# A change to a kernel

A Trainium2 kernel in raw Bass. Each change is traced through the code before it is run; then its result is given, and at the end why.

## The inputs

From the reference program:

~~~python
kernel_name = 'mk_adj_resnorm_d4_adj_r2_41ba8f'
~~~

The reference program's inputs, by name, type and shape:

~~~text
x: float32 [32, 256, 256]
adj: int32 [32, 256, 256]
L0_gnn_w: float32 [256, 256]
L0_gnn_a1: float32 [256, 1]
L0_gnn_a2: float32 [256, 1]
L1_gnn_attn_w: float32 [3, 512]
L1_gnn_attn_b: float32 [3]
L1_gnn_W1: float32 [3, 256, 1024]
L1_gnn_b1: float32 [3, 1024]
L1_gnn_W2: float32 [3, 1024, 256]
L1_gnn_b2: float32 [3, 256]
L1_gnn_g1: float32 [3, 256]
L1_gnn_beta1: float32 [3, 256]
L1_gnn_g2: float32 [3, 256]
L1_gnn_beta2: float32 [3, 256]
L2_gnn_attn_w_src: float32 [256]
L2_gnn_attn_w_dst: float32 [256]
L2_gnn_attn_b: float32 [1]
L3_gnn_W: float32 [256, 256]
L3_gnn_a: float32 [512, 1]
~~~

## The kernel

This version passes the check below. Parts that the changes do not touch are left out, as marked.

~~~python
import concourse.bass as bass
from concourse import mybir
from contextlib import ExitStack
F32 = mybir.dt.float32
F32R = mybir.dt.float32r
I32 = mybir.dt.int32
I8 = mybir.dt.int8
ALU = mybir.AluOpType
ACT = mybir.ActivationFunctionType
P = 128
GRAPHS, N, D = 32, 256, 256
PAIRS = GRAPHS // 2
T = 2 * N // P
KT = D // P
TOK = 2 * N
LAYERS, FF = 3, 1024
FT = FF // P
BLOCKS = 6
UNITS = BLOCKS * PAIRS
FFN = (1, 2, 3)
PROJ = (0, 5)
TOPK = 5
ALPHA = (0.1, 0.2, 0.2, 0.2, 0.2, 0.2)
EPS = 1e-5
BIG = 2.0 ** 64
FFN0 = FFN[0] * PAIRS
LAST = UNITS - PAIRS
V_ATT, V_B1, V_G1, V_BETA1, V_SRC, V_DST, V_ROWS = 0, 12, 36, 42, 48, 50, 52
def graph_stack(nc, x, adj, w0, a0_src, a0_dst, attn_w, attn_b, w1, b1, w2, b2, g1, beta1, g2, beta2,
# ... lines 30 to 33 left out
    x_outer = nc.dram_tensor("x_outer", (P, PAIRS * T, D), F32, kind="Internal").ap()
    w_split = nc.dram_tensor("w_split", (LAYERS, 4, P, KT * FF), F32, kind="Internal").ap()
    ctx = ExitStack()
    with ctx:
        def sb(name, shape, dt=F32):
            return ctx.enter_context(nc.sbuf_tensor(name, shape, dt))
        def sem(name):
            return ctx.enter_context(nc.semaphore(name))
# ... lines 42 to 48 left out
        a_rows = sb("a_rows", [P, 2, D])
        wa = sb("wa", [P, 2, 2, KT])
        dst_rep = sb("dst_rep", [P, 2, KT, P])
        vec_rows = sb("vec_rows", [V_ROWS, P])
        vec = sb("vec", [P, V_ROWS])
        score_b = sb("score_b", [P, BLOCKS])
# ... lines 55 to 57 left out
        x_front = sb("x_front", [P, T, D])
        x_mix = sb("x_mix", [P, T, D])
        xT = sb("xT", [P, KT, TOK])
        adj_mask = sb("adj_mask", [P, T, N], I8)
        loop_mask = sb("loop_mask", [P, T, N], I8)
        masked = sb("masked", [P, T, N])
# ... lines 64 to 67 left out
        h_hi = sb("h_hi", [P, KT, TOK], F32R)
        h_lo = sb("h_lo", [P, KT, TOK], F32R)
        h_res = sb("h_res", [P, T, D])
        act = sb("act", [P, 2, TOK])
        act_hi = sb("act_hi", [P, 4, TOK], F32R)
        act_lo = sb("act_lo", [P, 4, TOK], F32R)
        y2 = sb("y2", [P, T, D])
        s_col = sb("s_col", [P, T])
        row_max = sb("row_max", [P, T])
        z_max = sb("z_max", [P, T])
        m_col = sb("m_col", [P, T])
        exp_bias = sb("exp_bias", [P, 2, T])
        row_sum = sb("row_sum", [P, T])
        inv_sum = sb("inv_sum", [P, T])
# ... lines 82 to 88 left out
        hT = attn[:, :, :].rearrange("p (u a) n -> p u (a n)", u=KT)
# ... lines 90 to 92 left out
        bank = [ctx.enter_context(nc.psum_tensor(f"bank{i}", [P, 512], F32)) for i in range(8)]
        TR = bank[0:2]
        ACC = bank[2:4]
        HID = bank[4:8]
        MIXB, S_BANK, D_BANK = HID[0:2], HID[2], HID[3]
# ... lines 98 to 103 left out
        w1_in = sem("w1_in")
        w2_in = sem("w2_in")
        ident_ready = sem("ident_ready")
        vec_mm = sem("vec_mm")
        vec_ready = sem("vec_ready")
        wa_ready = sem("wa_ready")
        prep_ready = sem("prep_ready")
        bb_ready = sem("bb_ready")
        xs_in = sem("xs_in")
        xm_in = sem("xm_in")
        mask_in = sem("mask_in")
        adj_loaded = sem("adj_loaded")
        mask_made = sem("mask_made")
# ... lines 117 to 122 left out
        out_saved = sem("out_saved")
        x_turned = sem("x_turned")
        xT_ready = sem("xT_ready")
        scored = sem("scored")
        projected = sem("projected")
        values_ready = sem("values_ready")
        s_ready = sem("s_ready")
        max_ready = sem("max_ready")
        z_ready = sem("z_ready")
        m_ready = sem("m_ready")
        bias_ready = sem("bias_ready")
        exps_done = sem("exps_done")
        weights_made = sem("weights_made")
        inv_ready = sem("inv_ready")
        top_step = sem("top_step")
        attn_ready = sem("attn_ready")
# ... lines 139 to 152 left out
        hT_ready = sem("hT_ready")
        h_hi_ready = sem("h_hi_ready")
        h_ready = sem("h_ready")
        res_scaled = sem("res_scaled")
        res_ready = sem("res_ready")
        hid_done = sem("hid_done")
# ... lines 159 to 166 left out
        taken = sem("taken")
        block = ctx.enter_context(nc.Block())
        def rows(pair):
            return bass.ds(pair * T, T)
        def words(w):
            return w[:, :, :].rearrange("p k f -> p (k f)").bitcast(F32)
        def columns(b, which):
            if b in PROJ:
                return wa[:, PROJ.index(b), which, :]
            if b in FFN:
                c = V_ATT + ((b - 1) * 2 + which) * KT
                return vec[:, c:c + KT]
            c = V_DST if which else V_SRC
            return vec[:, c:c + KT]
        def proj_unit(g, b):
            return g if b == 0 else g - LAST + PAIRS
        def y_store(g, b):
            return g - {0: 0, 4: 3 * PAIRS, 5: 3 * PAIRS}[b]
        def drive(eng, step):
            def of(g):
                return int(g // PAIRS) if 0 <= g < UNITS else None
            def straight(k):
                step(k, of(k - 1), of(k), of(k + 1), of(k + 2))
            for k in (-2, -1):
                straight(k)
            for b in range(BLOCKS):
                first = 3 if b == 0 else 1
                for p in range(first):
                    straight(b * PAIRS + p)
                with eng.Fori(first, PAIRS - 3) as p:
                    step(p + b * PAIRS, b, b, b, b)
                for p in range(PAIRS - 3, PAIRS):
                    straight(b * PAIRS + p)
        def known(g, least=1):
            return not isinstance(g, int) or g >= least
        @block.sync
        def _(sp):
            ld = nc.allow_non_contiguous_dma(reason="small constants")
            ld.__enter__()
            sp.dma_start(x_front[:, :, :], x_t[:, 0:T, :]).then_inc(xs_in, 16)
            for base, src in ((V_ATT, attn_w.rearrange("l (r q) -> (l r) q", q=P)),
                              (V_B1, b1.rearrange("l (r q) -> (l r) q", q=P)),
# ... lines 209 to 212 left out
                sp.dma_start(vec_rows[base:base + src.shape[0], :], src).then_inc(consts_in, 16)
            sp.dma_start(score_b[:, 1:4], attn_b.unsqueeze(0).to_broadcast([P, LAYERS])).then_inc(consts_in, 16)
            sp.dma_start(score_b[:, 4:5], l2_b.unsqueeze(0).to_broadcast([P, 1])).then_inc(consts_in, 16)
            for i, src in enumerate((g1, beta1, g2, beta2)):
                for l in range(LAYERS):
                    sp.dma_start(norm_w[:, l, i, :], src[l:l + 1, :].to_broadcast([P, D])).then_inc(consts_in, 16)
            for l in range(LAYERS):
                sp.dma_start(y[:, l, :], b2[l:l + 1, :].to_broadcast([P, D])).then_inc(consts_in, 16)
            sp.dma_start(w_proj[:, :, :], w0.rearrange("(t p) n -> p t n", p=P)).then_inc(wproj_in, 16)
            for i, src in enumerate((a0_src, a0_dst)):
                sp.dma_start(a_rows[:, i, :], src.rearrange("n o -> o n").to_broadcast([P, D])).then_inc(wproj_in, 16)
            n = 0
            for l in reversed(range(LAYERS)):
# ... lines 226 to 232 left out
                    sp.dma_start(view, src).then_inc(chunk_in[n % 2], 16)
                    n += 1
                if l:
                    sp.wait_ge(chunk_split, n)
                    for i, part in enumerate((w1_hi, w1_lo, w2_hi, w2_lo)):
                        sp.dma_start(w_split[l, i], words(part)).then_inc(split_saved, 16)
            ld.__exit__(None, None, None)
            def load_mask(g, b):
                if known(g):
                    sp.wait_ge(max_ready, g)
                if b == 1 and isinstance(g, int):
                    sp.wait_ge(loops_made, min(g, PAIRS))
                sp.wait_ge(edges_saved, 16 * (g - b * PAIRS + 1))
                sp.sem_inc(taken, 1)
                sp.dma_start(adj_mask[:, :, :], edges[:, rows(g - b * PAIRS), :]).then_inc(mask_in, 16)
            def load_adj(g, b):
                a = proj_unit(g, b)
                if known(a):
                    sp.wait_ge(mask_made, a)
                if b == TOPK and isinstance(g, int):
                    sp.wait_ge(act_split, FT * 3 * PAIRS)
                sp.sem_inc(taken, 1)
                sp.dma_start(adj_in, adj_t[:, rows(g - b * PAIRS), :]).then_inc(adj_loaded, 16)
            def load_x(g, b, dst, done):
                if b - 1 in FFN:
                    sp.wait_ge(y2_saved, (g - PAIRS - FFN0 + 1) * 16)
                elif b > 0:
                    sp.wait_ge(y_saved, (y_store(g - PAIRS, b - 1) + 1) * 16)
                sp.sem_inc(taken, 1)
                src = x_t if b == 0 else state
                sp.dma_start(dst[:, :, :], src[:, rows(g - b * PAIRS), :]).then_inc(done, 16)
            def step(k, prev, cur, mid, front):
                if front in PROJ:
                    load_adj(k + 2, front)
                elif front is not None:
                    load_mask(k + 2, front)
                if prev in FFN:
                    if prev == FFN[-1]:
                        sp.wait_ge(normed[2], k - 1 - FFN[-1] * PAIRS + 1)
                    else:
                        sp.wait_ge(x_ready, k - 1 - FFN0 + 1)
                    sp.sem_inc(taken, 1)
                    sp.dma_start(state[:, rows(k - 1 - prev * PAIRS), :], y2[:, :, :]).then_inc(y2_saved, 16)
                if cur == FFN[-1]:
                    if known(k, FFN[-1] * PAIRS + 1):
# ... lines 278 to 282 left out
                if isinstance(k, int) and cur in FFN and k % PAIRS == 0 and cur != FFN[0]:
                    l = cur - 1
                    sp.wait_ge(ff_done, FT * (k - FFN0))
                    sp.dma_start(words(w2_hi), w_split[l, 2]).then_inc(w2_in, 16)
                    sp.dma_start(words(w2_lo), w_split[l, 3]).then_inc(w2_in, 16)
                if isinstance(k, int) and cur in FFN and k % PAIRS == PAIRS - 1 and cur != FFN[-1]:
                    l = cur
                    sp.wait_ge(split_saved, 16 * 4 * (LAYERS - 1))
                    sp.wait_ge(hid_done, FT * (k - FFN0 + 1))
                    sp.dma_start(words(w1_hi), w_split[l, 0]).then_inc(w1_in, 16)
                    sp.dma_start(words(w1_lo), w_split[l, 1]).then_inc(w1_in, 16)
                if isinstance(k, int) and k == 2 * PAIRS:
                    sp.wait_ge(projected, PAIRS)
                    sp.wait_ge(wa_ready, 2)
                    sp.dma_start(w_proj[:, :, :], w3.rearrange("(t p) n -> p t n", p=P)).then_inc(wproj_in, 16)
                    sp.dma_start(a_rows[:, :, :], a3.rearrange("(h n) o -> o h n", h=2).to_broadcast([P, 2, D]))\
                      .then_inc(wproj_in, 16)
                ahead = (k + 3) // PAIRS if isinstance(k, int) else front
                if ahead is not None and (not isinstance(k, int) or k + 3 < UNITS):
                    sp.wait_ge(x_turned, 2 * (k + 3))
                    load_x(k + 3, ahead, x_front, xs_in)
                if cur not in FFN and mid is not None:
                    if cur is not None:
                        sp.wait_ge(y_ready, k + 1)
                        sp.sem_inc(taken, 1)
                    load_x(k + 1, mid, x_mix, xm_in)
                if cur is not None and cur not in FFN:
# ... lines 310 to 319 left out
                    sp.wait_ge(loops_made, k + 2)
                    sp.sem_inc(taken, 1)
                    sp.dma_start(edges[:, rows(k + 1), :], loop_mask[:, :, :]).then_inc(edges_saved, 16)
                if mid in FFN and front is not None:
                    sp.wait_ge(y_ready, k + 2)
                    load_x(k + 2, front, x_mix, xm_in)
            drive(sp, step)
            sp.wait_ge(out_saved, 16 * PAIRS)
            sp.wait_ge(outer_saved, 16 * PAIRS)
        @block.gpsimd
        def _(pool):
            pool.memset(neg_half[:, :], -0.5)
            pool.memset(ident[:, :], 0.0).then_inc(ident_ready, 1)
            pool.wait_ge(ident_ready, 1)
            pool.affine_select(out=ident[:, :], in_=ident[:, :], compare_op=ALU.not_equal, fill=1.0, base=0,
                               pattern=[[-1, P]], channel_multiplier=1).then_inc(ident_ready, 1)
            pool.wait_ge(ident_ready, 2)
            pool.wait_ge(consts_in, 16 * (8 + 5 * LAYERS))
            pool.tensor_tensor(norm_w[:, :, 1, :], norm_w[:, :, 1, :], y[:, 0:LAYERS, :], ALU.add).then_inc(bb_ready, 1)
            pool.wait_ge(bb_ready, 1)
            def rsqrt(i, n):
                pool.wait_ge(var_ready[i], n + 1)
                pool.tensor_tensor(rstd[i][:, :], var_eps[i][:, :], neg_half[:, :], ALU.pow).then_inc(rstd_ready[i], 1)
            def wide(l, i):
                return norm_w[:, l:l + 1, i, :].to_broadcast([P, T, D])
            def step(k, prev, cur, mid, front):
                if mid == 0:
                    g = k + 1
                    pool.wait_ge(mask_made, g + 1)
                    if known(g):
                        pool.wait_ge(edges_saved, 16 * g)
                    pool.sem_inc(taken, 1)
                    pool.affine_select(out=loop_mask[:, :, :].rearrange("p (b i) j -> p b i j", b=2),
                                       in_=adj_mask[:, :, :].rearrange("p (b i) j -> p b i j", b=2),
                                       compare_op=ALU.not_equal, fill=0.0, base=0,
                                       pattern=[[0, 2], [P, KT], [-1, N]], channel_multiplier=1)\
                        .then_inc(loops_made, 1)
                if prev in FFN:
                    rsqrt(1, k - 1 - FFN0)
                if cur in FFN:
                    f = k - FFN0
                    pool.wait_ge(normed[0], k + 1)
                    if known(f):
                        pool.wait_ge(y2_ready, f)
                    pool.tensor_tensor(h_res[:, :, :], y[:, :, :], wide(cur - 1, 0), ALU.mult).then_inc(res_scaled, 1)
                    pool.wait_ge(res_scaled, f + 1)
                    pool.tensor_tensor(h_res[:, :, :], h_res[:, :, :], wide(cur - 1, 1), ALU.add).then_inc(res_ready, 1)
                if prev in FFN:
                    f = k - 1 - FFN0
                    pool.wait_ge(normed[1], f + 1)
                    pool.tensor_tensor(y2[:, :, :], y2[:, :, :], wide(prev - 1, 2), ALU.mult).then_inc(x_scaled, 1)
                    pool.wait_ge(x_scaled, f + 1)
                    pool.tensor_tensor(y2[:, :, :], y2[:, :, :], wide(prev - 1, 3), ALU.add).then_inc(x_ready, 1)
                    if prev == FFN[-1]:
                        n = k - 1 - prev * PAIRS
                        pool.wait_ge(x_ready, f + 1)
                        pool.wait_ge(saved_in, 16 * (n + 1))
                        pool.tensor_tensor(y2[:, :, :], y2[:, :, :], x_saved[:, :, :], ALU.add).then_inc(outer_added, 1)
                if cur is not None and cur not in FFN:
                    rsqrt(0, k)
                if mid in FFN:
                    rsqrt(0, k + 1)
                if prev == FFN[-1]:
                    rsqrt(2, k - 1 - prev * PAIRS)
            drive(pool, step)
        @block.scalar
        def _(act_e):
            act_e.wait_ge(vec_ready, 1)
            def gelu(k, cur, ft):
                f = k - FFN0
                act_e.wait_ge(hid_done, FT * f + ft + 1)
                if ft >= 2 or known(f):
                    act_e.wait_ge(act_split, FT * f + ft - 1)
                c = V_B1 + (cur - 1) * FT + ft
                act_e.activation(act[:, ft % 2, :], HID[ft % 4][:, :], ACT.Gelu, bias=vec[:, c:c + 1])\
                    .then_inc(act_ready, 1)
            def exps(g, cur, mid):
                act_e.wait_ge(bias_ready, g + 1)
                if cur in FFN:
                    act_e.wait_ge(h_ready, g - FFN0)
                elif known(g):
                    act_e.wait_ge(attn_turned, 2 * g)
                for t in range(T):
                    act_e.activation(attn[:, t, :], masked[:, t, :], ACT.Exp, bias=exp_bias[:, 0, t:t + 1])
                for t in range(T):
                    last = act_e.activation(masked[:, t, :], masked[:, t, :], ACT.Exp,
                                            bias=exp_bias[:, 1, t:t + 1], scale=ALPHA[mid])
                last.then_inc(exps_done, 1)
            def copy_xT(g, front):
                for u in range(KT):
                    act_e.wait_ge(x_turned, 2 * g + u + 1)
                    if known(g) and u == 0:
                        act_e.wait_ge(scored, g)
                        if front in PROJ and known(proj_unit(g, front)):
                            act_e.wait_ge(projected, proj_unit(g, front))
                        elif front == 1 and isinstance(g, int):
                            act_e.wait_ge(projected, PAIRS)
                    act_e.activation(xT[:, u, :], TR[u][:, :], ACT.Copy).then_inc(xT_ready, 1)
            def step(k, prev, cur, mid, front):
                g = k + 1
                if cur in FFN:
                    for ft in range(4):
                        gelu(k, cur, ft)
                elif front is not None:
                    copy_xT(k + 2, front)
                if mid is not None:
                    exps(g, cur, mid)
                if cur in PROJ:
                    act_e.wait_ge(elu_parts, proj_unit(k, cur) + 1)
                    act_e.activation(neg[:, :, :], neg[:, :, :], ACT.Exp).then_inc(elu_exp, 1)
                if cur in FFN:
                    for ft in range(4, FT - 1):
                        gelu(k, cur, ft)
                if mid is not None:
                    act_e.wait_ge(attn_turned, 2 * g + 1)
                    if known(g):
                        act_e.wait_ge(mixed, 2 * g)
                    act_e.activation(attnT[:, 0, :, :].rearrange("p a n -> p (a n)"), TR[0][:, :], ACT.Copy)\
                        .then_inc(attnT_a, 1)
                if cur in FFN:
                    gelu(k, cur, FT - 1)
                if cur in FFN and front is not None:
                    copy_xT(k + 2, front)
                if mid in FFN:
                    f = g - FFN0
                    for u in range(KT):
                        act_e.wait_ge(n_turned, 2 * f + u + 1)
                        cg, cb = V_G1 + (mid - 1) * KT + u, V_BETA1 + (mid - 1) * KT + u
                        act_e.activation(hT[:, u, :], TR[u][:, :], ACT.Identity, bias=vec[:, cb:cb + 1],
                                         scale=vec[:, cg:cg + 1]).then_inc(hT_ready, 1)
                if front in PROJ:
                    a = proj_unit(k + 2, front)
                    act_e.wait_ge(projected, a + 1)
                    if known(k + 2):
                        act_e.wait_ge(mixed, 2 * (k + 2))
                    if front == TOPK and isinstance(k, int):
                        act_e.wait_ge(outer_added, PAIRS)
                    for c in range(2):
                        act_e.activation(values[:, 2 * c:2 * c + 2, :].rearrange("p a n -> p (a n)"), ACC[c][:, :],
                                         ACT.Copy).then_inc(values_ready, 1)
            drive(act_e, step)
        @block.vector
        def _(dve):
# ... lines 463 to 475 left out
            def prepare(b):
                if b == TOPK:
                    dve.wait_ge(exps_done, (b - 1) * PAIRS + PAIRS - 1)
                    dve.wait_ge(weights_made, (b - 1) * PAIRS + PAIRS - 1)
                    project_vectors(1)
                if b >= 2:
                    dve.wait_ge(scored, (b - 1) * PAIRS)
                dve.tensor_scalar(dst_rep[:, b % 2, :, :], columns(b, 1).unsqueeze(2).to_broadcast([P, KT, P]),
                                  1.0 / BIG, None, ALU.mult).then_inc(prep_ready, 1)
            dve.wait_ge(bb_ready, 1)
            project_vectors(0)
# ... lines 487 to 491 left out
            for l in reversed(range(LAYERS)):
                for q in range(4):
# ... lines 494 to 504 left out
                    dve.wait_ge(chunk_part, n)
                    dve.tensor_tensor(lo, raw, hi.bitcast(F32), ALU.subtract).then_inc(chunk_split, 1)
            def layer_norm(i, n, buf):
                for t in range(T):
                    last = dve.bn_stats(stats[i][:, t, :], buf[:, t, :])
                last.then_inc(stats_done[i], 1)
                dve.wait_ge(stats_done[i], n + 1)
                dve.sem_inc(taken, 1)
                for t in range(T):
                    last = dve.bn_aggr(mean_var[i][:, t, :], stats[i][:, t, :])
                last.then_inc(moments[i], 1)
                dve.wait_ge(moments[i], n + 1)
                dve.tensor_scalar(var_eps[i][:, :], mean_var[i][:, :, 1], EPS, None, ALU.add).then_inc(var_ready[i], 1)
            def finish(i, n, buf):
                dve.wait_ge(rstd_ready[i], n + 1)
                for t in range(T):
                    last = dve.tensor_scalar(buf[:, t, :], buf[:, t, :], mean_var[i][:, t, 0:1], rstd[i][:, t:t + 1],
                                             ALU.subtract, ALU.mult)
                last.then_inc(normed[i], 1)
            def scores(g, cur, mid):
                if mid in PROJ:
                    a = proj_unit(g, mid)
                    dve.wait_ge(adj_loaded, 16 * (a + 1))
                    if known(g):
                        dve.wait_ge(max_ready, g)
                    if mid == 0 and known(g):
                        dve.wait_ge(loops_made, g)
                    dve.tensor_scalar(adj_mask[:, :, :], adj_in, 1.0, -1.0, ALU.is_lt, ALU.mult).then_inc(mask_made, 1)
                dve.wait_ge(scored, g + 1)
                if known(g):
                    dve.wait_ge(bias_ready, g)
                dve.tensor_scalar(s_col[:, :], S_BANK[:, 0:T], score_b[:, mid:mid + 1], None, ALU.add).then_inc(s_ready, 1)
                if mid in PROJ:
                    dve.wait_ge(mask_made, proj_unit(g, mid) + 1)
                else:
                    dve.wait_ge(mask_in, 16 * (g - PAIRS + 1))
                if known(g):
                    dve.wait_ge(attn_ready, g)
                dve.sem_inc(taken, 1)
                for t in range(T):
                    last = dve.tensor_tensor_reduce(out=masked[:, t, :], in0=D_BANK[:, (t // KT) * N:(t // KT + 1) * N],
                                                    in1=adj_mask[:, t, :], scale=BIG, scalar=-3.0e38, op0=ALU.add,
                                                    op1=ALU.max, accum_out=row_max[:, t:t + 1])
                last.then_inc(max_ready, 1)
                dve.wait_ge(max_ready, g + 1)
                dve.wait_ge(s_ready, g + 1)
                dve.tensor_tensor(z_max[:, :], s_col[:, :], row_max[:, :], ALU.add).then_inc(z_ready, 1)
                dve.wait_ge(z_ready, g + 1)
                dve.scalar_tensor_tensor(out=m_col[:, :], in0=z_max[:, :], scalar=ALPHA[mid], in1=z_max[:, :],
                                         op0=ALU.mult, op1=ALU.max).then_inc(m_ready, 1)
                dve.wait_ge(m_ready, g + 1)
                if known(g):
                    dve.wait_ge(exps_done, g)
                dve.tensor_tensor(exp_bias[:, 0, :], s_col[:, :], m_col[:, :], ALU.subtract)
                dve.scalar_tensor_tensor(out=exp_bias[:, 1, :], in0=s_col[:, :], scalar=ALPHA[mid], in1=m_col[:, :],
                                         op0=ALU.mult, op1=ALU.subtract).then_inc(bias_ready, 1)
            def weights(g, mid):
                dve.wait_ge(exps_done, g + 1)
                if known(g):
                    dve.wait_ge(inv_ready, g)
                for t in range(T):
                    last = dve.scalar_tensor_tensor(out=attn[:, t, :], in0=attn[:, t, :], scalar=1.0, in1=masked[:, t, :],
                                                    op0=ALU.mult, op1=ALU.max, accum_out=row_sum[:, t:t + 1])
                last.then_inc(weights_made, 1)
                dve.wait_ge(weights_made, g + 1)
                if mid == TOPK:
                    n = 3 * (g - LAST)
                    dve.sem_inc(taken, 1)
                    for t in range(T):
                        last = dve.max(top_a[:, t, :], attn[:, t, :])
                    last.then_inc(top_step, 1)
                    dve.wait_ge(top_step, n + 1)
                    dve.sem_inc(taken, 1)
                    for t in range(T):
                        last = dve.match_replace(masked[:, t, :], top_a[:, t, :], attn[:, t, :], -1.0)
                    last.then_inc(top_step, 1)
                    dve.wait_ge(top_step, n + 2)
                    dve.sem_inc(taken, 1)
                    for t in range(T):
                        last = dve.max(top_b[:, t, :], masked[:, t, :])
                    last.then_inc(top_step, 1)
                    dve.wait_ge(top_step, n + 3)
                dve.reciprocal(inv_sum[:, :], row_sum[:, :]).then_inc(inv_ready, 1)
                if mid == TOPK:
                    for t in range(T):
                        last = dve.scalar_tensor_tensor(out=attn[:, t, :], in0=attn[:, t, :], scalar=top_b[:, t, 7:8],
                                                        in1=attn[:, t, :], op0=ALU.is_ge, op1=ALU.mult)
                    last.then_inc(attn_ready, 1)
                else:
                    dve.sem_inc(attn_ready, 1)
            def copy_attnT(g):
                dve.wait_ge(attn_turned, 2 * g + 2)
                if known(g):
                    dve.wait_ge(mixed, 2 * g)
                dve.tensor_copy(attnT[:, 1, :, :].rearrange("p a n -> p (a n)"), TR[1][:, :]).then_inc(attnT_d, 1)
            def elu_split(g, b):
# ... lines 601 to 608 left out
                last.then_inc(elu_parts, 1)
            def residual(g, before, b):
                dve.wait_ge(xm_in, 16 * (g + 1))
                if before in FFN:
                    dve.wait_ge(res_scaled, g - FFN0)
                elif before is not None:
                    if before == BLOCKS - 1:
                        dve.wait_ge(out_saved, 16 * (g - LAST))
                    else:
                        dve.wait_ge(y_saved, 16 * (y_store(g - 1, before) + 1))
                    if before == 0:
                        dve.wait_ge(outer_saved, 16 * g)
                if b in PROJ:
                    a = proj_unit(g, b)
                    dve.wait_ge(elu_exp, a + 1)
                    dve.scalar_tensor_tensor(out=y[:, :, :], in0=neg[:, :, :], scalar=-1.0, in1=pos[:, :, :],
                                             op0=ALU.add, op1=ALU.add).then_inc(elu_sum, 1)
                    dve.wait_ge(elu_sum, a + 1)
                    dve.tensor_tensor(y[:, :, :], y[:, :, :], x_mix[:, :, :], ALU.add).then_inc(y_ready, 1)
                else:
                    dve.wait_ge(inv_ready, g + 1)
                    for t in range(T):
                        if t % 2 == 0:
                            dve.wait_ge(mixed, 2 * g + t // 2 + 1)
                        last = dve.scalar_tensor_tensor(out=y[:, t, :], in0=MIXB[t // 2][:, (t % 2) * D:(t % 2 + 1) * D],
                                                        scalar=inv_sum[:, t:t + 1], in1=x_mix[:, t, :],
                                                        op0=ALU.mult, op1=ALU.add)
                    last.then_inc(y_ready, 1)
                dve.wait_ge(y_ready, g + 1)
                layer_norm(0, g, y)
            def split_h(g):
                f = g - FFN0
                dve.wait_ge(hT_ready, 2 * f + 2)
                if known(f):
                    dve.wait_ge(hid_done, FT * f)
                dve.tensor_copy(h_hi[:, :, :], hT).then_inc(h_hi_ready, 1)
                dve.wait_ge(h_hi_ready, f + 1)
                dve.tensor_tensor(h_lo[:, :, :], hT, h_hi[:, :, :].bitcast(F32), ALU.subtract).then_inc(h_ready, 1)
            def split_act(k, ft):
                f = k - FFN0
                dve.wait_ge(act_ready, FT * f + ft + 1)
                if ft >= 4 or known(f):
                    dve.wait_ge(ff_done, FT * f + ft - 3)
                dve.tensor_copy(act_hi[:, ft % 4, :], act[:, ft % 2, :]).then_inc(act_hi_ready, 1)
                dve.wait_ge(act_hi_ready, FT * f + ft + 1)
                dve.tensor_tensor(act_lo[:, ft % 4, :], act[:, ft % 2, :], act_hi[:, ft % 4, :].bitcast(F32),
                                  ALU.subtract).then_inc(act_split, 1)
            def step(k, prev, cur, mid, front):
                if isinstance(k, int) and k % PAIRS == PAIRS - 2 and 0 < k and k // PAIRS + 1 in range(2, BLOCKS):
                    prepare(k // PAIRS + 1)
                if mid is not None:
                    scores(k + 1, cur, mid)
                f1 = k - 1 - FFN0
                if prev in FFN:
                    dve.wait_ge(ff_done, FT * (f1 + 1))
                    dve.wait_ge(res_ready, f1 + 1)
                    if known(f1):
                        dve.wait_ge(y2_saved, 16 * f1)
                    for c in range(2):
                        last = dve.tensor_tensor(y2[:, 2 * c:2 * c + 2, :].rearrange("p a n -> p (a n)"), ACC[c][:, :],
                                                 h_res[:, 2 * c:2 * c + 2, :].rearrange("p a n -> p (a n)"), ALU.add)
                    last.then_inc(y2_ready, 1)
                if cur in FFN:
                    split_act(k, 0)
                    split_act(k, 1)
                if prev in FFN:
                    dve.wait_ge(y2_ready, f1 + 1)
                    layer_norm(1, f1, y2)
                if cur in FFN:
                    split_act(k, 2)
                    split_act(k, 3)
                if prev in FFN:
                    finish(1, f1, y2)
                if cur in PROJ:
                    elu_split(k, cur)
                elif cur is not None and cur not in FFN:
                    residual(k, prev, cur)
                if mid is not None:
                    weights(k + 1, mid)
                if cur in PROJ:
                    residual(k, prev, cur)
                if cur in FFN:
                    split_act(k, 4)
                if mid is not None:
                    copy_attnT(k + 1)
                if cur in FFN:
                    for ft in range(5, FT):
                        split_act(k, ft)
                elif cur is not None:
                    finish(0, k, y)
                if mid in FFN:
                    residual(k + 1, cur, mid)
                    finish(0, k + 1, y)
                    split_h(k + 1)
                if prev == FFN[-1]:
                    n = k - 1 - prev * PAIRS
                    dve.wait_ge(outer_added, n + 1)
                    layer_norm(2, n, y2)
                    finish(2, n, y2)
            drive(dve, step)
        @block.tensor
        def _(pe):
            pe.wait_ge(ident_ready, 2)
            pe.wait_ge(consts_in, 16 * (8 + 5 * LAYERS))
            pe.transpose(TR[0][:, 0:V_ROWS], vec_rows[:, :], ident[0:V_ROWS, 0:V_ROWS]).then_inc(vec_mm, 1)
            pe.wait_ge(vec_ready, 1)
            def hidden(k, ft):
                f = k - FFN0
                if ft >= 4:
                    pe.wait_ge(act_ready, FT * f + ft - 3)
                if ft == 2:
                    pe.wait_ge(s_ready, k + 2)
                if ft == 3:
                    pe.wait_ge(max_ready, k + 2)
                o = HID[ft % 4][:, :]
                for c in range(KT):
                    col = slice(ft * P, (ft + 1) * P)
                    pe.matmul(o, w1_hi[:, c, col], h_hi[:, c, :], start=(c == 0), stop=False)
                    pe.matmul(o, w1_hi[:, c, col], h_lo[:, c, :], start=False, stop=False)
                    last = pe.matmul(o, w1_lo[:, c, col], h_hi[:, c, :], start=False, stop=(c == KT - 1))
                last.then_inc(hid_done, 1)
            def down(k, ft):
                f = k - FFN0
                pe.wait_ge(act_split, FT * f + ft + 1)
                if ft == 0 and known(f):
                    pe.wait_ge(y2_ready, f)
                for t in range(T):
                    o = ACC[t // 2][:, (t % 2) * D:(t % 2 + 1) * D]
                    col = slice(t * P, (t + 1) * P)
                    pe.matmul(o, act_hi[:, ft % 4, col], w2_hi[:, ft, :], start=(ft == 0 and t % 2 == 0), stop=False,
                              skip_group_check=True)
                    pe.matmul(o, act_hi[:, ft % 4, col], w2_lo[:, ft, :], start=False, stop=False, skip_group_check=True)
                    last = pe.matmul(o, act_lo[:, ft % 4, col], w2_hi[:, ft, :], start=False, stop=(ft == FT - 1),
                                     skip_group_check=True)
                last.then_inc(ff_done, 1)
            def turn_attn(g):
                pe.wait_ge(attn_ready, g + 1)
                for u in range(2):
                    for j in range(KT):
                        for i in range(KT):
                            last = pe.transpose(TR[u][:, (j * KT + i) * P:(j * KT + i + 1) * P],
                                                attn[:, u * KT + i, j * P:(j + 1) * P], ident[:, :])
                    last.then_inc(attn_turned, 1)
            def mix(k, g, cur, mid):
                if mid in PROJ:
                    pe.wait_ge(values_ready, 2 * (proj_unit(g, mid) + 1))
                else:
                    pe.wait_ge(xm_in, 16 * (g + 1))
                if cur in FFN:
                    pe.wait_ge(act_ready, FT * (k - FFN0) + 6)
                elif cur in PROJ:
                    pe.wait_ge(elu_parts, proj_unit(k, cur) + 1)
                elif cur is not None:
                    pe.wait_ge(y_ready, g)
                v = values if mid in PROJ else x_mix
                for u in range(2):
                    pe.wait_ge(attnT_a if u == 0 else attnT_d, g + 1)
                    for i in range(KT):
                        for j in range(KT):
                            last = pe.matmul(MIXB[u][:, i * D:(i + 1) * D], attnT[:, u, j, i * P:(i + 1) * P],
                                             v[:, u * KT + j, :], start=(j == 0), stop=(j == KT - 1))
                    last.then_inc(mixed, 1)
            def turn_x(g):
                pe.wait_ge(xs_in, 16 * (g + 1))
                for u in range(KT):
                    for t in range(T):
                        last = pe.transpose(TR[u][:, t * P:(t + 1) * P], x_front[:, t, u * P:(u + 1) * P], ident[:, :])
                    last.then_inc(x_turned, 1)
            def score(k, g, cur, front):
                pe.wait_ge(xT_ready, 2 * g + 2)
                if isinstance(g, int) and g % PAIRS == 0:
                    pe.wait_ge(prep_ready, g // PAIRS + 1)
                if cur in FFN:
                    pe.wait_ge(act_ready, FT * (k - FFN0) + FT)
                elif known(g):
                    pe.wait_ge(max_ready, g)
                    pe.wait_ge(s_ready, g)
                for c in range(KT):
                    pe.matmul(D_BANK[:, :], dst_rep[:, front % 2, c, :], xT[:, c, :], start=(c == 0), stop=(c == KT - 1))
                for t in range(T):
                    for c in range(KT):
                        last = pe.matmul(S_BANK[:, t:t + 1], xT[:, c, t * P:(t + 1) * P], columns(front, 0)[:, c:c + 1],
                                         start=(c == 0), stop=(c == KT - 1))
                last.then_inc(scored, 1)
                if front in PROJ:
                    a = proj_unit(g, front)
                    if known(a):
                        pe.wait_ge(values_ready, 2 * a)
                    if front == TOPK and isinstance(g, int):
                        pe.wait_ge(y2_ready, 3 * PAIRS)
                    for t in range(T):
                        for c in range(KT):
                            last = pe.matmul(ACC[t // 2][:, (t % 2) * D:(t % 2 + 1) * D], xT[:, c, t * P:(t + 1) * P],
                                             w_proj[:, c, :], start=(c == 0), stop=(c == KT - 1))
                    last.then_inc(projected, 1)
            def step(k, prev, cur, mid, front):
                g, g2 = k + 1, k + 2
                if cur in FFN:
                    if isinstance(k, int) and k % PAIRS == 0:
                        if cur == FFN[0]:
                            pe.wait_ge(chunk_split, 4 * LAYERS)
                        else:
                            pe.wait_ge(w1_in, 16 * 2 * (cur - 1))
                    pe.wait_ge(h_ready, k - FFN0 + 1)
                    for ft in range(4):
                        hidden(k, ft)
                    for ft in range(4):
                        if ft == 3:
                            turn_attn(g)
                        hidden(k, ft + 4)
                        if ft == 0 and isinstance(k, int) and k % PAIRS == 0 and cur != FFN[0]:
                            pe.wait_ge(w2_in, 16 * 2 * (cur - 1))
                        down(k, ft)
                    mix(k, g, cur, mid)
                    down(k, 4)
                    down(k, 5)
                    turn_x(g2)
                    down(k, 6)
                    down(k, 7)
                else:
                    if front is not None:
                        turn_x(g2)
                        score(k, g2, cur, front)
                    if mid is not None:
                        turn_attn(g)
                        mix(k, g, cur, mid)
                if mid in FFN:
                    pe.wait_ge(normed[0], g + 1)
                    if cur in FFN:
                        pe.wait_ge(xT_ready, 2 * g2 + 2)
                    for u in range(KT):
                        for t in range(T):
                            last = pe.transpose(TR[u][:, t * P:(t + 1) * P], y[:, t, u * P:(u + 1) * P], ident[:, :])
                        last.then_inc(n_turned, 1)
                if cur in FFN:
                    score(k, g2, cur, front)
            drive(pe, step)
_INS = ['x', 'adj', 'L0_gnn_w', 'L0_gnn_a1', 'L0_gnn_a2', 'L1_gnn_attn_w', 'L1_gnn_attn_b', 'L1_gnn_W1', 'L1_gnn_b1',
        'L1_gnn_W2', 'L1_gnn_b2', 'L1_gnn_g1', 'L1_gnn_beta1', 'L1_gnn_g2', 'L1_gnn_beta2', 'L2_gnn_attn_w_src',
        'L2_gnn_attn_w_dst', 'L2_gnn_attn_b', 'L3_gnn_W', 'L3_gnn_a']
_OUTS = [((GRAPHS, N, D), 'float32')]
def kernel(**inputs):
# ... lines 851 to 856 left out
    for name in _INS:
        a = _np.ascontiguousarray(inputs[name])
        arrays[f"in_{name}_dram"] = a
        args.append(nc.dram_tensor(f"in_{name}_dram", a.shape, _mybir.dt.from_np(a.dtype), kind="ExternalInput").ap())
    for i, (shape, dtype) in enumerate(_OUTS):
        dt = _mybir.dt.from_np(_np.dtype(dtype))
        args.append(nc.dram_tensor(f"out_{i}_dram", shape, dt, kind="ExternalOutput").ap())
# ... lines 864 to 868 left out
~~~

## The check

Each version is built for the chip and then run in the instruction-level simulator with its race detector on. The run must end, and the outputs must be finite and agree with the reference within bounds. A version can fail by a data race, a semaphore race, a deadlock, NaN or inf, wrong values, a read of memory that it has not written, or a refusal by the build. The simulator fills memory that was never written with NaN and refuses most reads of bytes that still belong to an earlier tile.

## Change 1, to the kernel above

~~~diff
--- before.py
+++ after.py
@@ -20,6 +20,7 @@
 FFN = (1, 2, 3)
 PROJ = (0, 5)
 TOPK = 5
+ROW_S = (1, 2)
 ALPHA = (0.1, 0.2, 0.2, 0.2, 0.2, 0.2)
 EPS = 1e-5
 BIG = 2.0 ** 64
@@ -72,6 +73,7 @@
         act_hi = sb("act_hi", [P, 4, TOK], F32R)
         act_lo = sb("act_lo", [P, 4, TOK], F32R)
         y2 = sb("y2", [P, T, D])
+        s_sum = sb("s_sum", [P, T])
         s_col = sb("s_col", [P, T])
         row_max = sb("row_max", [P, T])
         z_max = sb("z_max", [P, T])
@@ -107,6 +109,7 @@
         vec_mm = sem("vec_mm")
         vec_ready = sem("vec_ready")
         wa_ready = sem("wa_ready")
+        src_in = sem("src_in")
         prep_ready = sem("prep_ready")
         bb_ready = sem("bb_ready")
         xs_in = sem("xs_in")
@@ -126,6 +129,7 @@
         scored = sem("scored")
         projected = sem("projected")
         values_ready = sem("values_ready")
+        s_summed = sem("s_summed")
         s_ready = sem("s_ready")
         max_ready = sem("max_ready")
         z_ready = sem("z_ready")
@@ -236,6 +240,9 @@
                     sp.wait_ge(chunk_split, n)
                     for i, part in enumerate((w1_hi, w1_lo, w2_hi, w2_lo)):
                         sp.dma_start(w_split[l, i], words(part)).then_inc(split_saved, 16)
+            sp.wait_ge(wa_ready, 1)
+            for l in range(len(ROW_S)):
+                sp.dma_start(a_rows[:, l, :], attn_w[l:l + 1, 0:D].to_broadcast([P, D])).then_inc(src_in, 16)
             ld.__exit__(None, None, None)
             def load_mask(g, b):
                 if known(g):
@@ -261,6 +268,16 @@
                 sp.sem_inc(taken, 1)
                 src = x_t if b == 0 else state
                 sp.dma_start(dst[:, :, :], src[:, rows(g - b * PAIRS), :]).then_inc(done, 16)
+            def load_front(g, before):
+                b = g // PAIRS if isinstance(g, int) else before
+                if isinstance(g, int) and g >= UNITS:
+                    return
+                sp.wait_ge(x_turned, 2 * g)
+                sp.sem_inc(taken, 1)
+                if before in ROW_S:
+                    sp.wait_ge(s_summed, g - PAIRS)
+                    sp.sem_inc(taken, 1)
+                load_x(g, b, x_front, xs_in)
             def step(k, prev, cur, mid, front):
                 if front in PROJ:
                     load_adj(k + 2, front)
@@ -291,16 +308,14 @@
                     sp.wait_ge(hid_done, FT * (k - FFN0 + 1))
                     sp.dma_start(words(w1_hi), w_split[l, 0]).then_inc(w1_in, 16)
                     sp.dma_start(words(w1_lo), w_split[l, 1]).then_inc(w1_in, 16)
-                if isinstance(k, int) and k == 2 * PAIRS:
+                if isinstance(k, int) and k == 3 * PAIRS:
                     sp.wait_ge(projected, PAIRS)
-                    sp.wait_ge(wa_ready, 2)
+                    sp.wait_ge(s_summed, len(ROW_S) * PAIRS)
                     sp.dma_start(w_proj[:, :, :], w3.rearrange("(t p) n -> p t n", p=P)).then_inc(wproj_in, 16)
                     sp.dma_start(a_rows[:, :, :], a3.rearrange("(h n) o -> o h n", h=2).to_broadcast([P, 2, D]))\
                       .then_inc(wproj_in, 16)
-                ahead = (k + 3) // PAIRS if isinstance(k, int) else front
-                if ahead is not None and (not isinstance(k, int) or k + 3 < UNITS):
-                    sp.wait_ge(x_turned, 2 * (k + 3))
-                    load_x(k + 3, ahead, x_front, xs_in)
+                if front not in ROW_S:
+                    load_front(k + 3, front)
                 if cur not in FFN and mid is not None:
                     if cur is not None:
                         sp.wait_ge(y_ready, k + 1)
@@ -323,6 +338,8 @@
                 if mid in FFN and front is not None:
                     sp.wait_ge(y_ready, k + 2)
                     load_x(k + 2, front, x_mix, xm_in)
+                if front in ROW_S:
+                    load_front(k + 3, front)
             drive(sp, step)
             sp.wait_ge(out_saved, 16 * PAIRS)
             sp.wait_ge(outer_saved, 16 * PAIRS)
@@ -362,8 +379,6 @@
                     if known(f):
                         pool.wait_ge(y2_ready, f)
                     pool.tensor_tensor(h_res[:, :, :], y[:, :, :], wide(cur - 1, 0), ALU.mult).then_inc(res_scaled, 1)
-                    pool.wait_ge(res_scaled, f + 1)
-                    pool.tensor_tensor(h_res[:, :, :], h_res[:, :, :], wide(cur - 1, 1), ALU.add).then_inc(res_ready, 1)
                 if prev in FFN:
                     f = k - 1 - FFN0
                     pool.wait_ge(normed[1], f + 1)
@@ -379,6 +394,10 @@
                     rsqrt(0, k)
                 if mid in FFN:
                     rsqrt(0, k + 1)
+                if cur in FFN:
+                    f = k - FFN0
+                    pool.wait_ge(res_scaled, f + 1)
+                    pool.tensor_tensor(h_res[:, :, :], h_res[:, :, :], wide(cur - 1, 1), ALU.add).then_inc(res_ready, 1)
                 if prev == FFN[-1]:
                     rsqrt(2, k - 1 - prev * PAIRS)
             drive(pool, step)
@@ -396,7 +415,7 @@
             def exps(g, cur, mid):
                 act_e.wait_ge(bias_ready, g + 1)
                 if cur in FFN:
-                    act_e.wait_ge(h_ready, g - FFN0)
+                    act_e.wait_ge(h_ready, 2 * (g - FFN0))
                 elif known(g):
                     act_e.wait_ge(attn_turned, 2 * g)
                 for t in range(T):
@@ -530,10 +549,12 @@
                     if mid == 0 and known(g):
                         dve.wait_ge(loops_made, g)
                     dve.tensor_scalar(adj_mask[:, :, :], adj_in, 1.0, -1.0, ALU.is_lt, ALU.mult).then_inc(mask_made, 1)
+                if mid in ROW_S:
+                    dve.wait_ge(s_summed, g + 1 - PAIRS)
                 dve.wait_ge(scored, g + 1)
                 if known(g):
                     dve.wait_ge(bias_ready, g)
-                dve.tensor_scalar(s_col[:, :], S_BANK[:, 0:T], score_b[:, mid:mid + 1], None, ALU.add).then_inc(s_ready, 1)
+                dve.tensor_scalar(s_col[:, :], s_sum[:, :] if mid in ROW_S else S_BANK[:, 0:T], score_b[:, mid:mid + 1], None, ALU.add).then_inc(s_ready, 1)
                 if mid in PROJ:
                     dve.wait_ge(mask_made, proj_unit(g, mid) + 1)
                 else:
@@ -558,6 +579,17 @@
                 dve.tensor_tensor(exp_bias[:, 0, :], s_col[:, :], m_col[:, :], ALU.subtract)
                 dve.scalar_tensor_tensor(out=exp_bias[:, 1, :], in0=s_col[:, :], scalar=ALPHA[mid], in1=m_col[:, :],
                                          op0=ALU.mult, op1=ALU.subtract).then_inc(bias_ready, 1)
+            def source_sums(g, front):
+                dve.wait_ge(xs_in, 16 * (g + 1))
+                dve.wait_ge(src_in, 16 * len(ROW_S))
+                dve.wait_ge(s_ready, g)
+                dve.wait_ge(attn_ready, g)
+                dve.sem_inc(taken, 1)
+                for t in range(T):
+                    last = dve.tensor_tensor_reduce(out=masked[:, t, :], in0=x_front[:, t, :], in1=a_rows[:, front - 1, :],
+                                                    scale=1.0, scalar=0.0, op0=ALU.mult, op1=ALU.add,
+                                                    accum_out=s_sum[:, t:t + 1])
+                last.then_inc(s_summed, 1)
             def weights(g, mid):
                 dve.wait_ge(exps_done, g + 1)
                 if known(g):
@@ -638,12 +670,14 @@
                 layer_norm(0, g, y)
             def split_h(g):
                 f = g - FFN0
-                dve.wait_ge(hT_ready, 2 * f + 2)
-                if known(f):
-                    dve.wait_ge(hid_done, FT * f)
-                dve.tensor_copy(h_hi[:, :, :], hT).then_inc(h_hi_ready, 1)
-                dve.wait_ge(h_hi_ready, f + 1)
-                dve.tensor_tensor(h_lo[:, :, :], hT, h_hi[:, :, :].bitcast(F32), ALU.subtract).then_inc(h_ready, 1)
+                for u in range(KT):
+                    dve.wait_ge(hT_ready, 2 * f + u + 1)
+                    if known(f) and u == 0:
+                        dve.wait_ge(hid_done, FT * f)
+                    dve.tensor_copy(h_hi[:, u, :], hT[:, u, :]).then_inc(h_hi_ready, 1)
+                    dve.wait_ge(h_hi_ready, 2 * f + u + 1)
+                    dve.tensor_tensor(h_lo[:, u, :], hT[:, u, :], h_hi[:, u, :].bitcast(F32), ALU.subtract)\
+                        .then_inc(h_ready, 1)
             def split_act(k, ft):
                 f = k - FFN0
                 dve.wait_ge(act_ready, FT * f + ft + 1)
@@ -659,6 +693,9 @@
                 if mid is not None:
                     scores(k + 1, cur, mid)
                 f1 = k - 1 - FFN0
+                if prev == FFN[-1] and cur in FFN:
+                    split_act(k, 0)
+                    split_act(k, 1)
                 if prev in FFN:
                     dve.wait_ge(ff_done, FT * (f1 + 1))
                     dve.wait_ge(res_ready, f1 + 1)
@@ -668,7 +705,7 @@
                         last = dve.tensor_tensor(y2[:, 2 * c:2 * c + 2, :].rearrange("p a n -> p (a n)"), ACC[c][:, :],
                                                  h_res[:, 2 * c:2 * c + 2, :].rearrange("p a n -> p (a n)"), ALU.add)
                     last.then_inc(y2_ready, 1)
-                if cur in FFN:
+                if cur in FFN and prev != FFN[-1]:
                     split_act(k, 0)
                     split_act(k, 1)
                 if prev in FFN:
@@ -692,18 +729,25 @@
                 if mid is not None:
                     copy_attnT(k + 1)
                 if cur in FFN:
-                    for ft in range(5, FT):
-                        split_act(k, ft)
+                    split_act(k, 5)
+                    split_act(k, 6)
                 elif cur is not None:
                     finish(0, k, y)
                 if mid in FFN:
                     residual(k + 1, cur, mid)
+                if cur in FFN:
+                    split_act(k, 7)
+                if mid in FFN:
                     finish(0, k + 1, y)
-                    split_h(k + 1)
+                if front in ROW_S:
+                    source_sums(k + 2, front)
                 if prev == FFN[-1]:
                     n = k - 1 - prev * PAIRS
                     dve.wait_ge(outer_added, n + 1)
                     layer_norm(2, n, y2)
+                if mid in FFN:
+                    split_h(k + 1)
+                if prev == FFN[-1]:
                     finish(2, n, y2)
             drive(dve, step)
         @block.tensor
@@ -722,6 +766,8 @@
                     pe.wait_ge(max_ready, k + 2)
                 o = HID[ft % 4][:, :]
                 for c in range(KT):
+                    if ft == 0:
+                        pe.wait_ge(h_ready, 2 * f + c + 1)
                     col = slice(ft * P, (ft + 1) * P)
                     pe.matmul(o, w1_hi[:, c, col], h_hi[:, c, :], start=(c == 0), stop=False)
                     pe.matmul(o, w1_hi[:, c, col], h_lo[:, c, :], start=False, stop=False)
@@ -784,8 +830,9 @@
                     pe.wait_ge(max_ready, g)
                     pe.wait_ge(s_ready, g)
                 for c in range(KT):
-                    pe.matmul(D_BANK[:, :], dst_rep[:, front % 2, c, :], xT[:, c, :], start=(c == 0), stop=(c == KT - 1))
-                for t in range(T):
+                    last = pe.matmul(D_BANK[:, :], dst_rep[:, front % 2, c, :], xT[:, c, :], start=(c == 0),
+                                     stop=(c == KT - 1))
+                for t in range(T if front not in ROW_S else 0):
                     for c in range(KT):
                         last = pe.matmul(S_BANK[:, t:t + 1], xT[:, c, t * P:(t + 1) * P], columns(front, 0)[:, c:c + 1],
                                          start=(c == 0), stop=(c == KT - 1))
@@ -809,22 +856,21 @@
                             pe.wait_ge(chunk_split, 4 * LAYERS)
                         else:
                             pe.wait_ge(w1_in, 16 * 2 * (cur - 1))
-                    pe.wait_ge(h_ready, k - FFN0 + 1)
                     for ft in range(4):
                         hidden(k, ft)
                     for ft in range(4):
                         if ft == 3:
                             turn_attn(g)
                         hidden(k, ft + 4)
+                        if ft == 3:
+                            mix(k, g, cur, mid)
                         if ft == 0 and isinstance(k, int) and k % PAIRS == 0 and cur != FFN[0]:
                             pe.wait_ge(w2_in, 16 * 2 * (cur - 1))
                         down(k, ft)
-                    mix(k, g, cur, mid)
                     down(k, 4)
                     down(k, 5)
                     turn_x(g2)
                     down(k, 6)
-                    down(k, 7)
                 else:
                     if front is not None:
                         turn_x(g2)
@@ -841,6 +887,7 @@
                             last = pe.transpose(TR[u][:, t * P:(t + 1) * P], y[:, t, u * P:(u + 1) * P], ident[:, :])
                         last.then_inc(n_turned, 1)
                 if cur in FFN:
+                    down(k, 7)
                     score(k, g2, cur, front)
             drive(pe, step)
 _INS = ['x', 'adj', 'L0_gnn_w', 'L0_gnn_a1', 'L0_gnn_a2', 'L1_gnn_attn_w', 'L1_gnn_attn_b', 'L1_gnn_W1', 'L1_gnn_b1',
~~~

### Trace

1. Hunks in order.
 - `ROW_S = (1, 2)`, `s_sum` [P,4] F32 (16 bytes per partition) and semaphores `src_in`, `s_summed` are new.
 - Sync loads `attn_w` rows into `a_rows` after `wa_ready >= 1`.
 - `load_front` replaces the `ahead` load of `x_front`, and for front 1 or 2 runs last in the step.
 - The w3/a3 reload moves from k=32 to k=48, with `s_summed >= 32` replacing `wa_ready >= 2`.
 - Pool: the second `h_res` op moves behind `rsqrt(0, k+1)`.
 - `exps` waits for `h_ready` at twice the old count. `scores` reads `s_sum` for blocks 1 and 2. `source_sums` is new and writes `masked` and `s_sum`.
 - `split_h` works per u. The order of `split_act`, `residual`, `finish` and `split_h` changes.
 - PE: `hidden` waits per c; S_BANK matmuls go for ROW_S; `mix` moves before `down(3)`; `down(7)` moves behind the y transposes.

2. Does the early `a_rows` load overwrite rows still being read? The old code waited `wa_ready >= 2` before project_vectors(1) could run; how many of these increments project_vectors(0) gives is not shown, since its body is left out. So a wait for 1 alone is not shown here to be enough. But sync has already passed `sp.wait_ge(chunk_split, n)` with n=8 at l=1, assuming four chunks per layer, as `chunk_split, 4 * LAYERS` on PE states. Those increments sit on DVE instructions behind `project_vectors(0)`, and the Trainium skill's PSUM page calls the VectorE queue strict FIFO, with engine-attached increments firing on completion. So both reads are over. `a_rows` is loaded safely.

3. Values and operands: V_ATT has 12 rows of 128, so each layer has 512 = 2D, and source is `columns(b, 0)`, the first 256. `attn_w[l:l+1, 0:D]` matches, with `a_rows[:, front - 1, :]` for front 1 and 2. The reduce multiplies, scales by 1, adds from 0. `x_front`, `a_rows` and `masked` are SBUF tensors over all partitions, 256 elements each. `score_b` is still added. `src_in >= 32` covers both DMAs, so no unwritten byte is read.

4. `s_sum` counts: the first call is DVE step k=14, g=16. It waits `xs_in >= 272`, `s_ready >= 16`, `attn_ready >= 16`; scores(15) and weights(15) are earlier in that step. It makes `s_summed` 1. Step 15, scores(16), waits `g + 1 - PAIRS` = 1. A middle trip, k=30, g=32, makes 17; scores(32) waits 17. The last, k=45, g=47, makes 32. Overwriting `s_sum` waits `s_ready >= g`, thus the previous read is over.

5. Could `masked` still be in use when it becomes scratch? `weights(k+1)` waited `exps_done`, so ScalarE is done; it waited `weights_made`, so DVE's reads are done, before `attn_ready` rises. The next writer, scores(k+2), waits `s_summed` for this very unit. Closed.

6. `x_front` reuse: load_front(17, 1) at k=14 waits `x_turned >= 34` and `s_summed >= 1`, both being unit 16's readers. At k=45, g=48 has b=3 and before=2, and waits 32. At k=13, before=0, the x_turned wait suffices since units below 16 have no sum. At k=93, g=96 returns. In loops k+3 stays within the block, so `b = before` is right.

7. Can the late load deadlock? Sync step k first waits `y_ready >= k + 2`, i.e. residual(k+1), in DVE step k before source_sums(k+2). That residual needs `mix` in PE step k, whose turn_x(k+2) and x_mix come from sync step k-1. source_sums(k+2) also needs only that earlier load. At k=15 the chain is the same, with unit 17 loaded in sync step 14. No cycle.

8. Reload at k=48: `s_summed >= 32` covers all `a_rows` readers and, by DVE order, project_vectors(0)'s reads of `w_proj`; `projected >= 16` covers PE. prepare(5) runs at k=78. The dropped `wa_ready` wait is covered.

9. Pool: at step k the mult raises `res_scaled` to f+1, which residual(k+1) needs; rsqrt(0,k+1) then needs that residual's variance. The later add raises `res_ready`, first needed at DVE step k+1. The next mult waits `y2_ready >= f`, so it cannot overwrite `h_res` early. rsqrt(2) follows the add; its layer_norm(2) is independent of the add. No cycle.

10. `h_ready`: split_h gives 2f+1, 2f+2. PE for f=0 waits 1 then 2; for f=47, 95 then 96. exps at k=16 waits 2, at k=63 waits 96, which is all units, so `attn` (aliasing hT) is not overwritten early. `h_hi_ready` follows the same count. Writing u=1 while PE reads u=0 touches disjoint bytes, and both halves follow `hid_done >= 8f`. TR is next written by turn_attn, after PE has seen both halves.

11. Does the earlier `mix` stall? It comes after hidden(7) and down(0..2). It waits act_ready 8f+6: gelu(5) needs split_act(3), available. attnT_a follows gelu(6), which needs split_act(4), which needs `ff_done` 8f+1, down(0): issued. attnT_d follows split_act(4). DVE then does splits 5 and 6, needing down(1) and down(2): issued before mix. Residual needs mix. split_act(7) needs down(3), after mix and not dependent on residual. No cycle. MIXB is HID[0:2], whose last readers gelu(4), gelu(5) are covered by act_ready 8f+6. ACC is another pair of banks, so its open accumulation survives.

12. `down(7)` after the y transposes: these wait `normed[0]`, i.e. finish(0,k+1), after split_act(7), which needs only down(3). PE has done down(4..6) by then. TR is safe by the kept `xT_ready` wait. Score still waits act_ready 8f+8 before D_BANK (HID[3]). `ff_done` reaches 8(f+1) before DVE step k+1 needs it. Without S_BANK matmuls, `last` is the D_BANK matmul, so `scored` still counts one per unit.

13. Early split_act(0), split_act(1) with prev 3 need gelu(0), gelu(1), hidden and, by `ff_done`, down(4) and down(5) of the previous unit, which PE issued in step k-1; down(k,0) waits `y2_ready >= f`, whose add follows. layer_norm(2), then split_h, then finish(2): split_h's inputs come from PE and ScalarE step k, supplied by sync step k-1, so sync waiting on `normed[2]` blocks nothing.

14. Left out: project_vectors, elu_split, and parts of the sync step and of kernel; nothing printed hinges on them beyond step 2's reading. The space that `s_sum` adds is negligible. The riskiest new access is the `a_rows` load, closed by `sp.wait_ge(chunk_split, n)` at n=8. Next is the scratch write of `masked`, closed by `dve.wait_ge(attn_ready, g)` and the `s_summed` wait in `scores`. No fault was found; the forecast is a pass.

Verdict before the run: it passes the check (chance of passing: 87 in 100).

### Result

The version passed the check.

## Why change 1 passed

A near version deadlocked:

~~~text
DeadlockException: Deadlock detected!
simulate(): machine quiescent with 14 timeline(s) still parked — deadlock:
  Core 0: DVE waits for SP, SP waits for DVE.
  The program has branches, so an instruction said to be still to come may never run.
  Core 0: DVE is stuck at I-3329 (EventSemaphore, just before kernel.py:659): xm_in (Sem117) is 256 and must be >= 272. SP I-307 (DMACopy, kernel.py:270) would add 16, but comes 5 instructions after I-299, where SP is stuck; 24 more instructions would add to it.
  Core 0: SP is stuck at I-299 (Even
~~~

From that version to this one:

~~~diff
--- before.py
+++ after.py
@@ -269,4 +269,14 @@
                 src = x_t if b == 0 else state
                 sp.dma_start(dst[:, :, :], src[:, rows(g - b * PAIRS), :]).then_inc(done, 16)
+            def load_front(g, before):
+                b = g // PAIRS if isinstance(g, int) else before
+                if isinstance(g, int) and g >= UNITS:
+                    return
+                sp.wait_ge(x_turned, 2 * g)
+                sp.sem_inc(taken, 1)
+                if before in ROW_S:
+                    sp.wait_ge(s_summed, g - PAIRS)
+                    sp.sem_inc(taken, 1)
+                load_x(g, b, x_front, xs_in)
             def step(k, prev, cur, mid, front):
                 if front in PROJ:
@@ -305,12 +315,6 @@
                     sp.dma_start(a_rows[:, :, :], a3.rearrange("(h n) o -> o h n", h=2).to_broadcast([P, 2, D]))\
                       .then_inc(wproj_in, 16)
-                ahead = (k + 3) // PAIRS if isinstance(k, int) else front
-                if ahead is not None and (not isinstance(k, int) or k + 3 < UNITS):
-                    sp.wait_ge(x_turned, 2 * (k + 3))
-                    sp.sem_inc(taken, 1)
-                    if front in ROW_S:
-                        sp.wait_ge(s_summed, k + 3 - PAIRS)
-                        sp.sem_inc(taken, 1)
-                    load_x(k + 3, ahead, x_front, xs_in)
+                if front not in ROW_S:
+                    load_front(k + 3, front)
                 if cur not in FFN and mid is not None:
                     if cur is not None:
@@ -335,4 +339,6 @@
                     sp.wait_ge(y_ready, k + 2)
                     load_x(k + 2, front, x_mix, xm_in)
+                if front in ROW_S:
+                    load_front(k + 3, front)
             drive(sp, step)
             sp.wait_ge(out_saved, 16 * PAIRS)
~~~

The fragile place is the order inside sync step k=15, where block 0 hands over to block 1. Unit 16's `x_mix` is loaded in that step by `load_x(k + 1, mid, x_mix, xm_in)`. DVE step 15 runs `residual(16)`, which waits `xm_in` for 272, and only afterwards `source_sums(17)`, which raises `s_summed` to 2. `load_front(18, 1)` waits for exactly that 2.

`if front in ROW_S:` followed by `load_front(k + 3, front)` as the last lines of the step puts this wait behind the `x_mix` loads of units 16 and 17, so DVE gets its 272 and reaches `source_sums(17)`.

The near version waited `s_summed, k + 3 - PAIRS` before those loads. Its message fits: `xm_in` is 256 (units 0 to 15 loaded), DVE needs 272, and SP I-307, which would add 16, comes after I-299, where SP is stuck. The text naming I-299's semaphore is cut off; of the waits SP meets in step 15 before that load, only `s_summed` for 2 needs a DVE instruction behind `residual(16)`.

Rule, from the code and the message: a wait on one queue must not precede the DMA that the awaited instruction's own queue needs first.

On a chip. No chip run of this version is shown, and a pass in the simulator leaves that open.

The trace in hindsight. The forecast was right. Step 7 looked at the right place and got the no-cycle result, but a false fact carried it. It says "x_mix come from sync step k-1" and "At k=15 the chain is the same": unit 16's `x_mix` is loaded in sync step 15 itself, since `cur` is 0 there, so the order inside that step decides. Its "Sync step k first waits `y_ready >= k + 2`" is also false at k=14, the first step with the late load: `mid` is 0 there, and that step's order was not traced. Step 14 then ranked `a_rows` and `masked` as riskiest instead. Step 2 left open how many `wa_ready` increments the left-out `project_vectors(0)` gives, and rested on four chunks per layer, which `chunk_split, 4 * LAYERS` supports. The pass does not show either count; it shows only that the `a_rows` load raced with nothing in the simulator.

To carry over. When a DMA load gains a wait on another engine's new instruction, list what that engine must finish before it, and check that no DMA it needs sits later on the same queue, above all at the step where blocks hand over.
